# A change to a kernel

A Trainium2 kernel in raw Bass. Each change is traced through the code before it is run; then its result is given, and at the end why.

## The inputs

The reference program's inputs, by name, type and shape:

~~~text
L0_attn_x: float32 [8, 512, 256]
L0_attn_wq: float32 [64, 256]
L0_attn_wk: float32 [64, 256]
L0_attn_wv: float32 [64, 256]
L0_attn_wo: float32 [256, 64]
L0_ffn_gate_w: float32 [8, 256]
L0_ffn_wg: float32 [8, 256, 352]
L0_ffn_wu: float32 [8, 256, 352]
L0_ffn_wd: float32 [8, 352, 256]
L0_ffn_swg: float32 [256, 704]
L0_ffn_swu: float32 [256, 704]
L0_ffn_swd: float32 [704, 256]
L1_attn_Wq: float32 [256, 256]
L1_attn_bq: float32 [256]
L1_attn_Wk: float32 [256, 256]
L1_attn_bk: float32 [256]
L1_attn_Wv: float32 [256, 256]
L1_attn_bv: float32 [256]
L1_attn_Wp: float32 [256, 256]
L1_attn_bp: float32 [256]
L1_ffn_W1: float32 [8, 256, 1024]
L1_ffn_W2: float32 [8, 1024, 256]
L1_ffn_Wg: float32 [256, 8]
L1_ffn_bg: float32 [8]
~~~

## The kernel

This version passes the check below. Parts that the changes do not touch are left out, as marked.

~~~python
from contextlib import ExitStack
import concourse.bass as bass
from concourse import mybir
F32 = mybir.dt.float32
F32R = mybir.dt.float32r
BF16 = mybir.dt.bfloat16
I32 = mybir.dt.int32
ALU = mybir.AluOpType
ACT = mybir.ActivationFunctionType
AX = mybir.AxisListType
P = 128
B, N, E = 8, 512, 256
TPB = N // P
NT = B * TPB
EC = E // P
D0 = 64
NX = 8
TOP = (2, 1)
INTER = 352
SI = 704
HID = 1024
NBLK = (NT * TOP[0] + NX - 1, NT * TOP[1] + NX - 1)
NBLK0, NBLK1 = NBLK
H, DH = 16, 16
G = 4
NG = H // G
ROWS_H = 3 * DH
ROWS_S, ROWS_T = 2 * ROWS_H, 2 * ROWS_H + 4
SLOTS = 4
EPS = 1e-5
MASKED = -3.0e38
DC = 3
IC = [P, P, INTER - 2 * P]
SC = [P] * 5 + [SI - 5 * P]
NC = len(SC)
HC = HID // P
CH = 4
PACE, LEAD, LAST_STAGE = 3, 10, 10
MIX_STEPS = LEAD + NC * B + 2
ROUTED_AT = PACE * (B - 1) + LAST_STAGE + 1
NU = B * NG
UNIT = 2 * TPB
BATCH = UNIT * NG
FIRST_STEP, LAST_STEP = -48, BATCH * (B - 1) + 76
AGAIN_AT = 14
def due(step, k):
    b, rest = divmod(step - k, PACE)
    return [b] if rest == 0 and 0 <= b < B else []
def chunk(step, k):
    n = step - LEAD - k
    return [divmod(n, NC)] if 0 <= n < NC * B else []
def unit(step, first, n):
    u, i = divmod(step - first, UNIT)
    return [(u, i)] if 0 <= u < NU and i < n else []
def batch(step, first, n=1):
    b, i = divmod(step - first, BATCH)
    return [(b, i)] if 0 <= b < B and i < n else []
def spread(step, at):
    return [(b, n) for n, first in enumerate(at) for b, _ in batch(step, first)]
def qk_due(step):
    return spread(step, (-13, -10, 3, 6))
def v_due(step):
    return spread(step, (-12, -4, 4, 12))
def residual_due(step):
    return spread(step, (58, 62))
def values_due(step):
    return [(u, 0) for u, _ in unit(step, 21, 1)] + [(u, 1) for u, _ in unit(step, 25, 1)]
def window(i):
    return max(i - 1, 0) * P, min(i + 2, TPB) * P
def norm_numbers():
    number = {}
    for step in range(MIX_STEPS):
        for k, norm in ((7, 1), (0, 0)):
            for b in due(step, k):
                number[norm, b] = len(number)
    for step in range(FIRST_STEP, LAST_STEP):
        for first, norm in ((63, 3), (-27, 2)):
            for b, _ in batch(step, first):
                number[norm, b] = len(number)
    return number
NORM = norm_numbers()
def build(nc, a, out):
    ctx = ExitStack()
    with ctx:
        def sb(name, shape, dt=F32):
            return ctx.enter_context(nc.sbuf_tensor(name, shape, dt))
        def sem(name):
            return ctx.enter_context(nc.semaphore(name))
        X = sb("X", [P, NT, E])
        ARENA = 32768
        arena_at = nc.sbuf_base
        arena = sb("arena", [P, ARENA])
        def over(name, word, shape, dt):
            return nc.alloc_sbuf_tensor_at(name, shape, dt, offset=arena_at + 4 * word)
        kz = over("kz", 17408, [P, SLOTS, G, N], F32R)
        qT = over("qT", 25600, [P, SLOTS, G // 2, N], F32R)
# ... lines 97 to 102 left out
        before = sb("before", [P, P])
# ... lines 104 to 131 left out
        normed = [nc.dram_tensor(f"normed{l}", [NT * P, E], F32, kind="Internal").ap() for l in range(2)]
        resid = nc.dram_tensor("resid", [NT * P, E], F32, kind="Internal").ap()
        results = nc.dram_tensor("results", [NBLK0 * P, E], F32, kind="Internal").ap()
        strips = nc.dram_tensor("strips", [2, 2, H // 2, 3, DH, N], F32, kind="Internal").ap()
        psum = ctx.enter_context(nc.psum_tensor("psum", [P, 8, 512], F32))
# ... lines 137 to 216 left out
        sil0_made, hsil_made, h_made, tokens_made, part_made = (
            sem(n) for n in ("sil0_made", "hsil_made", "h_made", "tokens_made", "part_made"))
        (pads_zeroed, key_pads_made, pads_made, moe_added, bias_added, v_made, hi_made, lo_made, max_T_made,
         mx_made, maxima_made, p_exped, p_masked, less_made, shift_made, oT_made, rec_made, o_made, oT2_made, proj_added) = (
            sem(n) for n in (
                "pads_zeroed", "key_pads_made", "pads_made", "moe_added", "bias_added", "v_made", "hi_made", "lo_made",
                "max_T_made", "mx_made", "maxima_made", "p_exped", "p_masked", "less_made", "shift_made", "oT_made", "rec_made",
                "o_made", "oT2_made", "proj_added"))
# ... lines 225 to 297 left out
        def fill(e, key, bk):
            if bk in in_bank:
                e.wait_ge(*emptied(*in_bank[bk]))
            fills[bk] += 1
            in_bank[bk], bank_of[key], done[key] = key, bk, (bank_full[bk], fills[bk])
        turns = {}
        def next_of(ring):
            n = turns.get(ring, 0)
            turns[ring] = n + 1
            return ring[n % len(ring)]
        def qk_number(b, c, i):
            return 4 * b + 2 * c + i
        PLACED, KEPT = 3, 3
        A_RING, H_RING = (6, 7), ((2, 3), (4, 5))
        S_RING, AGAIN, O_BANK, M_RING = (0, 1, 2), (3, 4), 5, (6, 7)
        def xn_slot(norm, b):
            return NORM[norm, b] % 2
        def norm_number(norm, b):
            return NORM[norm, b] - 2 * B
        def kept_before(norm, b):
            n = NORM[norm, b]
            return sum(k % 2 == n % 2 and k < n for (m, _), k in NORM.items() if m in (1, 3))
        HOT_AT, SLOTS_AT, SLOT_AT, EXPERT_AT = (17, 48), (33, 59), (39, 62), (42, 65)
        PIECES_BEFORE = (0, TOP[0] * NT // CH)
        COUNTS_STEP, PIECES_STEP = 8, 16
        ROUTE_AT, INVERT_AT = (2048, 4096), (0, 0)
        V_NAMES = ("lg", "sc", "eq", "cand", "hot0", "hot1", "tot", "incl")
        def route_tiles(l):
            return {n: carve(work, ROUTE_AT[l] + 256 * i, NT, NX) for i, n in enumerate(V_NAMES)}
# ... lines 327 to 335 left out
        def pe_turn_batch(e, norm, b, ring):
            s = xn_slot(norm, b)
            e.wait_ge(xn_made, NORM[norm, b] + 1)
            for c in range(EC):
                bk = next_of(ring)
                fill(e, ("turn", norm, b, c), bk)
                for t in range(TPB):
                    m = e.transpose(psum[:, bk, t * P:(t + 1) * P], xn[:, s, t, c * P:(c + 1) * P], ident[:, :])
                m.then_inc(bank_full[bk], 1)
        def pe_gate(e, l, b, src, norm, ring):
            e.wait_ge(xnT_act, NORM[norm, b] + 1)
            e.wait_ge(xnT_dve, NORM[norm, b] + 1)
            bk = next_of(ring)
            fill(e, ("gate", l, b), bk)
            for t in range(TPB):
                for c in range(EC):
                    m = e.matmul(psum[:, bk, t * NX:(t + 1) * NX], src[:, c, t * P:(t + 1) * P], w_gate[:, l, c, :],
                                 start=(c == 0), stop=(c == EC - 1))
            m.then_inc(bank_full[bk], 1)
# ... lines 355 to 381 left out
        def pe_fold(e, b):
            bk = next_of(A_RING)
            fill(e, ("fold", b), bk)
            e.wait_ge(en_made, b + 1)
            e.matmul(psum[0:D0, bk, 0:E], en_sb[0:D0, b % 2, :], w_o, start=True, stop=True).then_inc(bank_full[bk], 1)
# ... lines 387 to 412 left out
        def pe_shared_down(e, b, c):
# ... lines 414 to 418 left out
            for t in range(TPB):
                m = e.matmul(psum[:, t // 2, (t % 2) * E:(t % 2 + 1) * E], aT_s[0:w, q, t * P:(t + 1) * P], sdn[0:w, c, :],
                             start=(c == 0 and t % 2 == 0), stop=(c == NC - 1 and t % 2 == 1), skip_group_check=True)
                if c == NC - 1 and t % 2 == 1:
                    m.then_inc(bank_full[t // 2], 1)
                elif c < NC - 1 and t == TPB - 1:
                    m.then_inc(aTs_read, 1)
        def pe_counts(e, l, ring, chosen):
            bk = next_of(ring)
            fill(e, ("counts", l), bk)
            e.wait_ge(route_step, HOT_AT[l])
            flat = chosen.rearrange("p t x -> p (t x)")
            e.matmul(psum[:, bk, 0:256], before[:, :], flat, start=True, stop=True)
            e.matmul(psum[:, bk, 256:512], ones[:, :], flat, start=True, stop=True).then_inc(bank_full[bk], 1)
        def pe_piece(e, l, n, ring):
# ... lines 434 to 440 left out
            for t in range(CH):
                m = e.matmul(psum[:, bk, 0:3 * NBLK[l]], hot_r[n % 4][:, t, :],
                             hot_b[n % 4][:, t, :, :].rearrange("p k b -> p (k b)"),
                             start=(n == 0 and t == 0), stop=(n == last and t == CH - 1))
            if n == last:
                m.then_inc(bank_full[bk], 1)
# ... lines 447 to 477 left out
        def pe_turn_rows(e, l, b, xs, bk):
            fill(e, ("rows", l, b), bk)
            e.wait_ge(rows_got[b % 3], 16 * (b // 3 + 1 + (ROWS_BEFORE[b % 3] if l else 0)))
            for c in range(EC):
                m = e.transpose(psum[:, bk, c * P:(c + 1) * P], xs[:, b % 3, c * P:(c + 1) * P], ident[:, :])
            m.then_inc(bank_full[bk], 1)
        ROWS_BEFORE = [len(range(i, NBLK0, 3)) for i in range(3)]
# ... lines 485 to 525 left out
        def pe_scores(e, u, i, half):
            slot = u % SLOTS
            lo_key, hi_key = window(i)
            w = hi_key - lo_key
            if i == 0 and half == 0:
                e.wait_ge(qk_placed[slot], 16 * PLACED * (u // SLOTS + 1))
            for k in range(2):
                hd = 2 * half + k
                if k == 0 or w > 2 * P:
                    bk = next_of(S_RING)
                    fill(e, ("scores", u, i, hd), bk)
                    at = 0
                else:
                    at = w
                    bank_of["scores", u, i, hd] = bk
                    done["scores", u, i, hd] = done["scores", u, i, hd - 1]
                    in_bank[bk] = ("scores", u, i, hd)
                m = e.matmul(psum[:, bk, at:at + w], qT[0:ROWS_S, slot, half, i * P:(i + 1) * P],
                             kz[0:ROWS_S, slot, hd, lo_key:hi_key], start=True, stop=True)
                if k == 1 or w > 2 * P:
                    m.then_inc(bank_full[bk], 1)
        def pe_again(e, u, j, half):
            slot = u % SLOTS
            lo_q, hi_q = window(j)
            w = hi_q - lo_q
            if j == 0 and half == 0:
                e.wait_ge(max_placed, 16 * 2 * (u + 1))
            for k in range(2):
                hd = 2 * half + k
                if w > 2 * P:
                    bk, at = AGAIN[k], 0
                else:
                    bk, at = AGAIN[half], w * k
                if k == 0 or w > 2 * P:
                    fill(e, ("again", u, j, hd), bk)
                else:
                    bank_of["again", u, j, hd], done["again", u, j, hd] = bk, done["again", u, j, hd - 1]
                m = e.matmul(psum[:, bk, at:at + w], kz[0:ROWS_T, slot, hd, j * P:(j + 1) * P],
                             qT[0:ROWS_T, slot, half, lo_q:hi_q], start=True, stop=True)
                if k == 1 or w > 2 * P:
                    m.then_inc(bank_full[bk], 1)
        def pe_maxima(e, u):
            bk = next_of(M_RING)
            fill(e, ("maxima", u), bk)
            e.wait_ge(maxima_made, 2 * (u + 1))
            for t in range(TPB):
                m = e.transpose(psum[0:2 * G, bk, t * P:(t + 1) * P],
                                max_parts[:, t, :, :].rearrange("p h s -> p (h s)").bitcast(F32), ident[:, :])
            m.then_inc(bank_full[bk], 1)
        def pe_values(e, u, j):
            b, g = divmod(u, NG)
            lo, hi = window(j)
            if j == 0:
                fill(e, ("values", u), O_BANK)
            e.wait_ge(v_made, TPB * b + j + 1)
            e.wait_ge(p_masked, u * TPB + j + 1)
            for hh in range(G):
                m = e.matmul(psum[32 * hh:32 * hh + 32, O_BANK, lo:hi], v32[:, b % 2, j, G * g + hh, :],
                             pT[:, j, hh, 0:hi - lo], start=(j == 0), stop=(j == TPB - 1), skip_group_check=True)
            if j < TPB - 1:
                m.then_inc(pT_read, 1)
            else:
                m.then_inc(bank_full[O_BANK], 1)
        def pe_out_rows(e, u):
            bk = next_of(M_RING)
            fill(e, ("o", u), bk)
            e.wait_ge(oT_made, u + 1)
            for t in range(TPB):
                m = e.transpose(psum[:, bk, t * P:(t + 1) * P], oT[:, t * P:(t + 1) * P], ident[:, :])
            m.then_inc(bank_full[bk], 1)
        def pe_qk(e, b, c, i):
            xs = NORM[2, b] % 2
            if c == 0 and i == 0:
                e.wait_ge(xnT_act, NORM[2, b] + 1)
                e.wait_ge(xnT_dve, NORM[2, b] + 1)
                if b == 0:
                    e.wait_ge(wc_loaded, 16 * 2)
            bk = next_of(M_RING)
            fill(e, ("qk", b, c, i), bk)
            n0 = (1 - i) * E + c * P
            for k in range(EC):
                m = e.matmul(psum[:, bk, :], w_qkv[:, k, n0:n0 + P], xnT[:, xs, k, :], start=(k == 0), stop=(k == EC - 1))
            m.then_inc(bank_full[bk], 1)
        def pe_v(e, b, t):
            xs = NORM[2, b] % 2
            bk = next_of(M_RING)
            fill(e, ("v", b, t), bk)
            for k in range(EC):
                m = e.matmul(psum[:, bk, 0:E], xnT[:, xs, k, t * P:(t + 1) * P], w_qkv[:, k, 2 * E:3 * E],
                             start=(k == 0), stop=(k == EC - 1))
            m.then_inc(bank_full[bk], 1)
        def pe_project(e, b, c):
            bk = next_of(M_RING)
            fill(e, ("project", b, c), bk)
            e.wait_ge(o_made, NG * (b + 1))
            for t in range(TPB):
                m = e.transpose(psum[:, bk, t * P:(t + 1) * P], o[:, t, c * P:(c + 1) * P], ident[:, :])
            m.then_inc(bank_full[bk], 1)
        def pe_residual(e, b, half):
            bk = next_of(M_RING)
            fill(e, ("residual", b, half), bk)
            e.wait_ge(oT2_made, 2 * (b + 1))
            for t in (2 * half, 2 * half + 1):
                for c in range(EC):
                    m = e.matmul(psum[:, bk, (t % 2) * E:(t % 2 + 1) * E], oT2[:, c, t * P:(t + 1) * P], w_p[:, c, :],
                                 start=(c == 0), stop=(c == EC - 1))
            m.then_inc(bank_full[bk], 1)
        def pe_attention(e):
            for s in range(FIRST_STEP, LAST_STEP):
                for u, i in unit(s, 0, UNIT):
                    pe_scores(e, u, *divmod(i, 2))
                for u, i in unit(s, AGAIN_AT, UNIT):
                    pe_again(e, u, *divmod(i, 2))
                for u, i in values_due(s):
                    pe_values(e, u, 2 * i)
                    pe_values(e, u, 2 * i + 1)
                for u, _ in unit(s, 28, 1):
                    pe_out_rows(e, u)
                for b, t in qk_due(s):
                    pe_qk(e, b, *divmod(t, 2))
                for b, t in v_due(s):
                    pe_v(e, b, t)
                for b, _ in batch(s, -17):
                    pe_turn_batch(e, 2, b, M_RING)
                for b, _ in batch(s, 55):
                    pe_project(e, b, 0)
                    pe_project(e, b, 1)
                for b, half in residual_due(s):
                    pe_residual(e, b, half)
                for b, _ in batch(s, 71):
                    pe_turn_batch(e, 3, b, M_RING)
                for b, _ in batch(s, 74):
                    pe_gate(e, 1, b, xnT[:, NORM[3, b] % 2, :, :], 3, M_RING)
                for u, _ in unit(s, UNIT, 1):
                    pe_maxima(e, u)
        def pe_route1(e):
            pe_counts(e, 1, M_RING, chosen1)
            for n in range(TOP[1] * NT // CH):
                pe_piece(e, 1, n, M_RING)
        def pe_experts1(e):
            e.wait_ge(route_step, EXPERT_AT[1])
            for s in range(NBLK1 + 5):
                b = s - 5
                if b >= 0:
                    fill(e, ("down1", b), 7)
                    e.wait_ge(aT_made[1], 2 * (b + 1))
                    x = e.value_load(blk_expert[0:1, 1, b:b + 1], min_val=0, max_val=NX - 1)
                    for c in range(HC):
                        m = e.matmul(psum[:, 7, 0:E], hT1[:, b % 2, c * P:(c + 1) * P], w2[:, bass.ds(x, 1), c, :],
                                     start=(c == 0), stop=(c == HC - 1))
                    m.then_inc(bank_full[7], 1)
                b = s - 4
                if 0 <= b < NBLK1:
                    e.wait_ge(h_made, b + 1)
# ... lines 680 to 705 left out
        def _(e):
            pe_mix(e)
            pe_experts0(e)
            pe_attention(e)
            pe_route1(e)
            pe_experts1(e)
        def act_turned(e, norm, b, dst):
            e.wait_ge(*done["turn", norm, b, 0])
            e.activation(dst, psum[:, bank_of["turn", norm, b, 0], :], ACT.Copy).then_inc(xnT_act, 1)
        def xnT_free(e, norm, b):
            before_it = [k for k, n in NORM.items() if n == NORM[norm, b] - 2]
            if norm == 0 and b >= 2:
                e.wait_ge(*done["q0", b - 2])
            if norm in (2, 3) and before_it[0][0] == 2:
                e.wait_ge(*done["v", before_it[0][1], TPB - 1])
                e.wait_ge(*done["qk", before_it[0][1], EC - 1, 1])
            if norm in (2, 3) and before_it[0][0] == 3:
                e.wait_ge(*done["gate", 1, before_it[0][1]])
        def act_mix(e):
# ... lines 725 to 766 left out
        def act_turned_rows(e, l, b, xsT):
            if b >= 2:
                e.wait_ge(*done["up0" if l == 0 else "up1", b - 2, 1])
            e.wait_ge(*done["rows", l, b])
            e.activation(xsT[:, b % 2, :], psum[:, bank_of["rows", l, b], 0:E], ACT.Copy).then_inc(xsT_made[l], 1)
        def act_experts0(e):
            e.wait_ge(s_added, B)
            for s in range(NBLK0 + 5):
                b = s - 3
                if 0 <= b < NBLK0:
                    if b >= 2:
                        e.wait_ge(*done["h0", b - 2])
                    e.wait_ge(*done["up0", b, 0])
                    e.activation(hsil[:, b % 2, :], psum[:, bank_of["up0", b, 0], 0:INTER],
                                 ACT.Silu).then_inc(sil0_made, 1)
                b = s - 2
                if 0 <= b < NBLK0:
                    act_turned_rows(e, 0, b, xsT0)
        def act_attention(e):
            e.wait_ge(*done["down0", NBLK0 - 1])
            for s in range(FIRST_STEP, LAST_STEP):
                for u, i in unit(s, AGAIN_AT, UNIT):
                    act_exp(e, u, *divmod(i, 2))
                for u, i in values_due(s):
                    if i == 1:
                        if u > 0:
                            e.wait_ge(*done["o", u - 1])
                        e.wait_ge(*done["values", u])
                        e.activation(oT, psum[:, O_BANK, :], ACT.Copy).then_inc(oT_made, 1)
                for b, t in qk_due(s):
                    act_high(e, b, *divmod(t, 2))
                for b, _ in batch(s, -17):
                    xnT_free(e, 2, b)
                    act_turned(e, 2, b, xnT[:, NORM[2, b] % 2, 0, :])
                for b, _ in batch(s, 55):
                    act_projected(e, b, 0)
                    act_projected(e, b, 1)
                for b, _ in batch(s, 71):
                    xnT_free(e, 3, b)
                    act_turned(e, 3, b, xnT[:, NORM[3, b] % 2, 0, :])
                for u, _ in unit(s, UNIT, 1):
                    act_maxima(e, u)
                for first, norm in ((-25, 2), (65, 3)):
                    for b, t in batch(s, first, TPB):
                        act_norm(e, norm, b, t)
        def act_norm(e, norm, b, t):
            n, s = NORM[norm, b], xn_slot(norm, b)
            if t == 0:
                e.wait_ge(shift_made, norm_number(norm, b) + 1)
                last = [k for k, m in NORM.items() if m == n - 2][0]
                e.wait_ge(*done["turn", *last, EC - 1])
                e.wait_ge(normed_kept[s], 16 * kept_before(norm, b))
            i = b * TPB + t
            m = e.activation(xn[:, s, t, :], X[:, i, :], ACT.Identity, bias=shift[:, i:i + 1], scale=rstd[:, i:i + 1])
            if t == TPB - 1:
                m.then_inc(xn_made, 1)
        def act_exp(e, u, j, half):
            w = window(j)[1] - window(j)[0]
            if half == 0 and u == 0 and j == 0:
                e.wait_ge(moe_added, 2 * TPB)
            if half == 0 and u > 0:
                if j < TPB - 1:
                    e.wait_ge(pT_read, (u - 1) * (TPB - 1) + j + 1)
                else:
                    e.wait_ge(*done["values", u - 1])
            bk = bank_of["again", u, j, 2 * half]
            for i in range(2):
                e.wait_ge(*done["again", u, j, 2 * half + i])
            if w > 2 * P:
                src = psum[:, bk:bk + 2, 0:w]
            else:
                src = psum[:, bk, :].rearrange("p (h n) -> p h n", h=2)
            e.activation(pT[:, j, 2 * half:2 * half + 2, 0:w], src, ACT.Exp, scale=1.0 / E ** 0.5).then_inc(p_exped, 1)
        def act_maxima(e, u):
            if u > 0:
                e.wait_ge(max_placed, 16 * 2 * u)
            e.wait_ge(*done["maxima", u])
            e.activation(max_T[0:2 * G, :], psum[0:2 * G, bank_of["maxima", u], :], ACT.Copy).then_inc(max_T_made, 1)
        def act_projected(e, b, c):
            if c == 0 and b > 0:
                e.wait_ge(*done["residual", b - 1, 1])
            e.wait_ge(*done["project", b, c])
            e.activation(oT2[:, c, :], psum[:, bank_of["project", b, c], :], ACT.Copy).then_inc(oT2_made, 1)
        def act_high(e, b, c, i):
            if EC * b + c > 0:
                e.wait_ge(strips_kept[i], 16 * KEPT * (EC * b + c))
            if qk_number(b, c, i) == 0:
                e.wait_ge(bias_loaded, 16 * 4)
            e.wait_ge(*done["qk", b, c, i])
            e.activation(hi[:, i, :], psum[:, bank_of["qk", b, c, i], :], ACT.Identity,
                         bias=b_qk[:, i, c:c + 1]).then_inc(hi_made, 1)
        def act_experts1(e):
            for s in range(NBLK1 + 5):
                b = s - 3
                if 0 <= b < NBLK1:
                    if b >= 2:
                        e.wait_ge(*done["h1", b - 2, 1])
                    e.wait_ge(*done["up1", b, 1])
                    first = bank_of["up1", b, 0]
                    e.activation(h1[:, b % 2, :], psum[:, first:first + 2, :].rearrange("p a n -> p (a n)"),
                                 ACT.Gelu_apprx_tanh).then_inc(h_made, 1)
                b = s - 2
# ... lines 869 to 871 left out
        def _(e):
            act_mix(e)
            act_experts0(e)
            act_attention(e)
            act_experts1(e)
        n_stats = [0]
        def dve_stats(e, t):
            n = n_stats[0]
            n_stats[0] += 1
            e.bn_stats(stats[:, t % (2 * TPB), :], X[:, t, :]).then_inc(stats_made, 1)
        def dve_scale(e, norm, b):
            ts = range(b * TPB, (b + 1) * TPB)
            n = NORM[norm, b]
            e.wait_ge(stats_made, n_stats[0])
            for t in ts:
                m = e.bn_aggr(mv[:, t, :], stats[:, t % (2 * TPB), :])
            m.then_inc(mv_made, 1)
            e.wait_ge(mv_made, n + 1)
            s = slice(b * TPB, (b + 1) * TPB)
            if norm >= 2:
                e.tensor_scalar(less[:, s], mv[:, s, 0], -1.0, None, ALU.mult).then_inc(less_made, 1)
            e.tensor_scalar(veps[:, s], mv[:, s, 1], EPS, None, ALU.add).then_inc(veps_made, 1)
# ... lines 894 to 907 left out
        def dve_turned(e, norm, b, dst):
            e.wait_ge(*done["turn", norm, b, 1])
            e.tensor_copy(dst, psum[:, bank_of["turn", norm, b, 1], :]).then_inc(xnT_dve, 1)
        def dve_gate(e, l, b):
            e.wait_ge(*done["gate", l, b])
            e.tensor_copy(logits[:, b * TPB:(b + 1) * TPB, :],
                          psum[:, bank_of["gate", l, b], 0:TPB * NX].rearrange("p (t x) -> p t x", x=NX)
                          ).then_inc(logits_made, 1)
# ... lines 916 to 925 left out
        def dve_mix(e):
            dve_consts(e)
            finder = dve_find(e, 0)
            for s in range(MIX_STEPS):
# ... lines 930 to 943 left out
                for b in due(s, 7):
                    e.wait_ge(a_added, 2 * (b + 1))
                    for t in range(TPB):
                        dve_stats(e, b * TPB + t)
                    dve_scale(e, 1, b)
                for b in due(s, 6):
# ... lines 950 to 977 left out
                for b in due(s, 0):
                    e.wait_ge(x_loaded[b], 16)
                    for t in range(TPB):
                        dve_stats(e, b * TPB + t)
                    dve_scale(e, 0, b)
                if s >= ROUTED_AT:
# ... lines 984 to 988 left out
        def dve_route(e, l):
# ... lines 990 to 994 left out
            def then(instruction):
                n_route[0] += 1
                instruction.then_inc(route_step, 1)
                e.wait_ge(route_step, n_route[0])
# ... lines 999 to 1060 left out
            cmp = carve(work, at + 256 * 3, NX, NT)
            n_x, upto, first = small[:, 8, 0:NX], small[:, 9, 0:NX], small[:, 10, 0:NX]
            then(e.tensor_tensor(
                cmp, blk_first[:, :].rearrange("p (o t) -> p o t", o=1).broadcast_to([P, NX, NT]),
# ... lines 1065 to 1071 left out
            yield
            then(e.tensor_tensor(first, upto, n_x, ALU.subtract))
            yield
            then(e.tensor_scalar(first, first, float(P), None, ALU.mult))
            yield
            then(e.tensor_tensor(tot, tot, first.rearrange("p (x o) -> p x o", o=1).broadcast_to([P, NX, NT]), ALU.add))
            yield
            slot = carve(work, at + 256 * 7, NT, NX)
# ... lines 1080 to 1101 left out
        def dve_invert(e, l):
# ... lines 1103 to 1105 left out
            for i in range(2):
                stored = sum(n % 2 == i for (m, _), n in NORM.items() if m == 1 or (l == 1 and m == 3))
                e.wait_ge(normed_kept[i], 16 * stored)
            for j in range(top):
# ... lines 1110 to 1118 left out
                for q in range(NT // CH):
                    n = j * (NT // CH) + q
                    s = n % 4
                    ts = slice(q * CH, (q + 1) * CH)
                    spread = lambda v, w: v.rearrange("p (t o) -> p t o", o=1).broadcast_to([P, CH, w])
                    repeat = lambda v: v.rearrange("p (o n) -> p o n", o=1).broadcast_to([P, CH, v.shape[1]])
                    if n >= 4:
                        e.wait_ge(pieces_read, PIECES_BEFORE[l] - l + n - 3)
                    e.tensor_tensor(hot_r[s], repeat(count[:, :]), spread(part[:, 2, ts], P), ALU.is_equal)
                    e.tensor_tensor(hot_b[s][:, :, 2, :], repeat(blk_no[:, 0:nblk]), spread(part[:, 3, ts], nblk),
                                    ALU.is_equal).then_inc(hot_made, 1)
                    e.wait_ge(hot_made, PIECES_BEFORE[l] + n + 1)
                    e.tensor_tensor(hot_b[s][:, :, 0, :], hot_b[s][:, :, 2, :], spread(count[:, ts], nblk), ALU.mult)
                    e.tensor_scalar(hot_b[s][:, :, 1, :], hot_b[s][:, :, 2, :], row_no[:, 0:1], None,
                                    ALU.mult).then_inc(pieces_made, 1)
# ... lines 1134 to 1154 left out
        def dve_find(e, l):
            yield from dve_route(e, l)
            yield from dve_invert(e, l)
# ... lines 1158 to 1169 left out
                        e.wait_ge(*done["down0", b - 2])
                    e.wait_ge(*done["h0", b])
                    e.tensor_copy(aT0[:, b % 2, 0:2 * P], psum[:, bk, 0:2 * P])
                    e.tensor_copy(aT0[0:IC[2], b % 2, 2 * P:3 * P], psum[0:IC[2], bk, 2 * P:3 * P]).then_inc(aT_made[0], 1)
                b = s - 3
                if 0 <= b < NBLK0:
                    e.wait_ge(sil0_made, b + 1)
                    e.wait_ge(*done["up0", b, 1])
                    e.tensor_tensor(hsil[:, b % 2, :], hsil[:, b % 2, :], psum[:, bank_of["up0", b, 1], 0:INTER],
                                    ALU.mult).then_inc(hsil_made, 1)
        def dve_attention(e):
            e.wait_ge(*done["down0", NBLK0 - 1])
            for s in range(FIRST_STEP, LAST_STEP):
                for u, _ in unit(s, UNIT, 1):
                    dve_maxima(e, u)
                for u, i in unit(s, 0, UNIT):
                    t, half = divmod(i, 2)
                    dve_mask(e, u, t, 2 * half)
                    dve_mask(e, u, t, 2 * half + 1)
                for u, _ in unit(s, 28, 1):
                    dve_out_rows(e, u)
                for b, t in qk_due(s):
                    dve_low(e, b, *divmod(t, 2))
                for b, t in v_due(s):
                    dve_v(e, b, t)
                for b, _ in batch(s, -17):
                    xnT_free(e, 2, b)
                    dve_turned(e, 2, b, xnT[:, NORM[2, b] % 2, 1, :])
                for b, half in residual_due(s):
                    dve_residual(e, b, half)
                for b, _ in batch(s, 71):
                    xnT_free(e, 3, b)
                    dve_turned(e, 3, b, xnT[:, NORM[3, b] % 2, 1, :])
                for b, _ in batch(s, 74):
                    dve_gate(e, 1, b)
                for b, i in spread(s, range(-42, -42 + 4 * TPB, 2)):
                    t, j = b * TPB + i // 2, i % 2
                    dve_add_fetched(e, t, j)
                    if j == 1:
                        e.wait_ge(moe_added, 2 * t + 2)
                        dve_stats(e, t)
                for b, i in residual_due(s):
                    e.wait_ge(proj_added, 2 * b + i + 1)
                    for t in (2 * i, 2 * i + 1):
                        dve_stats(e, b * TPB + t)
                for first, norm in ((-27, 2), (63, 3)):
                    for b, _ in batch(s, first):
                        dve_scale(e, norm, b)
        def got_slot(t, j):
            if t < TPB:
                return first_got[:, 2 * t + j, :], gathered[2 * t + j], 16
            k = 2 * (t - TPB) + j
            return c_got[:, k % 4, :], gathered[k % 4], 16 * (k // 4 + 2)
        def dve_add_fetched(e, t, j):
            src, got, n = got_slot(t, j)
            if j == 0:
                e.wait_ge(s_added, t // TPB + 1)
            else:
                e.wait_ge(moe_added, 2 * t + 1)
            e.wait_ge(got, n)
            e.scalar_tensor_tensor(X[:, t, :], src, top_w[:, j, t:t + 1], X[:, t, :], ALU.mult,
                                   ALU.add).then_inc(moe_added, 1)
        def dve_v(e, b, t):
            if t == 0:
                e.wait_ge(pads_made, 1)
                if b >= 2:
                    e.wait_ge(*done["values", NG * (b - 2) + NG - 1])
                if b == 0:
                    e.wait_ge(bias_loaded, 16 * 4)
            e.wait_ge(*done["v", b, t])
            e.tensor_tensor(v32[:, b % 2, t, :, 0:DH], heads(psum[:, bank_of["v", b, t], 0:E]), heads(b_v[:, :]),
                            ALU.add).then_inc(v_made, 1)
        def dve_low(e, b, c, i):
            e.wait_ge(hi_made, qk_number(b, c, i) + 1)
            e.scalar_tensor_tensor(lo[:, i, :], psum[:, bank_of["qk", b, c, i], :], b_qk[:, i, c:c + 1],
                                   hi[:, i, :].bitcast(F32), ALU.add, ALU.subtract).then_inc(lo_made, 1)
        def dve_mask(e, u, i, hd):
            b, g = divmod(u, NG)
            lo_key, hi_key = window(i)
            w, off, n = hi_key - lo_key, i * P - lo_key, (u * TPB + i) * G + hd
            at = w * (hd % 2) if w <= 2 * P else 0
            if n >= 2:
                e.wait_ge(mx_made, n - 1)
            e.wait_ge(*done["scores", u, i, hd])
            e.tensor_tensor_reduce(
                masked[:, n % 2, 0:w], psum[:, bank_of["scores", u, i, hd], at:at + w], mask[:, P - off:P - off + w], 1.0,
                MASKED, ALU.add, ALU.max, mx[:, b % 2, i, G * g + hd:G * g + hd + 1]).then_inc(mx_made, 1)
# ... lines 1257 to 1266 left out
        def dve_out_rows(e, u):
            b, g = divmod(u, NG)
            v = psum[:, bank_of["o", u], :].rearrange("p (t h f) -> p t h f", t=TPB, h=G)
            if g == 0 and b > 0:
                e.wait_ge(*done["project", b - 1, 1])
            if u > 0:
                e.wait_ge(o_made, u)
            e.wait_ge(*done["o", u])
            e.reciprocal(rec, v[:, :, :, DH]).then_inc(rec_made, 1)
            e.wait_ge(rec_made, u + 1)
            e.tensor_tensor(o[:, :, G * DH * g:G * DH * (g + 1)].rearrange("p t (h d) -> p t h d", h=G), v[:, :, :, 0:DH],
                            rec.rearrange("p t (h i) -> p t h i", i=1).broadcast_to([P, TPB, G, DH]),
                            ALU.mult).then_inc(o_made, 1)
        def dve_residual(e, b, half):
            t0 = b * TPB + 2 * half
            e.wait_ge(bias_added, b + 1)
            e.wait_ge(*done["residual", b, half])
            e.tensor_tensor(X[:, t0:t0 + 2, :].rearrange("p t c -> p (t c)"), X[:, t0:t0 + 2, :].rearrange("p t c -> p (t c)"),
                            psum[:, bank_of["residual", b, half], :], ALU.add).then_inc(proj_added, 1)
# ... lines 1286 to 1328 left out
        def pool_scale(e, norm, b):
            s = slice(b * TPB, (b + 1) * TPB)
            e.wait_ge(veps_made, NORM[norm, b] + 1)
            e.tensor_tensor(rstd[:, s], veps[:, s], minus_half[:, s], ALU.pow).then_inc(rstd_made, 1)
            if norm >= 2:
                e.wait_ge(less_made, norm_number(norm, b) + 1)
                e.wait_ge(rstd_made, NORM[norm, b] + 1)
                e.tensor_tensor(shift[:, s], less[:, s], rstd[:, s], ALU.mult).then_inc(shift_made, 1)
        def pool_rows(e, l, b, xs):
            if b >= 3:
                e.wait_ge(*done["rows", l, b - 3])
            e.indirect_dma_start(out=xs[:, b % 3, :], out_offset=None, in_=normed[l],
                                 in_offset=bass.IndirectOffsetOnAxis(ap=token_of[:, l, b:b + 1], axis=0)
                                 ).then_inc(rows_got[b % 3], 16)
        def pool_experts0(e):
            e.wait_ge(tokens_made, 1)
            for s in (B - 2, B - 1):
                e.wait_ge(*done["energy", s])
            for i in range(2):
                e.wait_ge(normed_kept[i], 16 * sum(n % 2 == i for (m, _), n in NORM.items() if m == 1))
            for b in range(NBLK0):
                pool_rows(e, 0, b, xs0)
                if b % 4 == 0 and 0 < b <= 4 * SLOTS:
                    pool_key_pads(e, b // 4 - 1, b)
        def pool_fetch(e, t, j):
            dst, got, _ = got_slot(t, j)
            if t == 0 and j == 0:
                for i in range(3):
                    e.wait_ge(result_kept[i], 16 * len(range(i, NBLK0, 3)))
                e.wait_ge(*done["down0", NBLK0 - 1])
            n = 2 * t + j
            if t >= TPB and n - 2 * TPB >= 4:
                e.wait_ge(moe_added, n - 3)
            e.indirect_dma_start(out=dst, out_offset=None, in_=results,
                                 in_offset=bass.IndirectOffsetOnAxis(ap=slot_of[:, j, t:t + 1], axis=0)
                                 ).then_inc(got, 16)
        def pool_key_pads(e, i, b):
            if i == 0:
                for bk in (0, 1):
                    e.wait_ge(*done["y", B - 1, bk])
                e.wait_ge(*done["gate", 0, B - 1])
            ones_at = kz[ROWS_S:ROWS_T, i, :, :]
            e.wait_ge(rows_got[b % 3], 16 * (b // 3 + 1))
            e.memset(kz[0:ROWS_S, i, :, :].bitcast(F32), 0.0)
            e.memset(ones_at.bitcast(F32), 1.0).then_inc(pads_zeroed, 1)
            e.wait_ge(pads_zeroed, i + 1)
            e.affine_select(out=ones_at[:, 0::2, :], in_=ones_at[:, 0::2, :].bitcast(F32), compare_op=ALU.is_ge, fill=0.0, base=1,
                            pattern=[[0, G // 2], [0, N]], channel_multiplier=-1)
            e.affine_select(out=ones_at[:, 1::2, :], in_=ones_at[:, 1::2, :].bitcast(F32), compare_op=ALU.is_ge, fill=0.0, base=-2,
                            pattern=[[0, G // 2], [0, N]], channel_multiplier=1).then_inc(key_pads_made, 1)
            e.wait_ge(key_pads_made, i + 1)
        def pool_value_pads(e):
            e.memset(v32[:, :, :, :, DH + 1:], 0.0)
            e.memset(v32[:, :, :, :, DH:DH + 1], 1.0).then_inc(pads_made, 1)
        def pool_attention(e):
            for s in range(FIRST_STEP, LAST_STEP):
                for b, _ in batch(s, -20):
                    t0 = b * TPB
                    e.wait_ge(xn_made, NORM[2, b] + 1)
                    if b == 0:
                        e.wait_ge(bias_loaded, 16 * 4)
                    e.tensor_tensor(X[:, t0:t0 + TPB, :], X[:, t0:t0 + TPB, :],
                                    b_p[:, :].rearrange("p (o c) -> p o c", o=1).broadcast_to([P, TPB, E]),
                                    ALU.add).then_inc(bias_added, 1)
                for u, j in [(u, i // 2) for u, i in unit(s, AGAIN_AT, UNIT) if i % 2 == 1]:
                    w = window(j)[1] - window(j)[0]
                    e.wait_ge(p_exped, (u * TPB + j + 1) * 2)
                    if j > 0:
                        m = e.affine_select(out=pT[:, j, :, 0:P], in_=pT[:, j, :, 0:P], compare_op=ALU.is_ge, fill=0.0,
                                            base=0, pattern=[[0, G], [1, P]], channel_multiplier=-1)
                    if j < TPB - 1:
                        m = e.affine_select(out=pT[:, j, :, w - P:w], in_=pT[:, j, :, w - P:w], compare_op=ALU.is_ge,
                                            fill=0.0, base=0, pattern=[[0, G], [-1, P]], channel_multiplier=1)
                    m.then_inc(p_masked, 1)
                for b, i in spread(s, range(FIRST_STEP, FIRST_STEP + 4 * TPB, 2)):
                    pool_fetch(e, b * TPB + i // 2, i % 2)
                if s == -22:
                    pool_value_pads(e)
                for first, norm in ((-27, 2), (63, 3)):
                    for b, _ in batch(s, first):
                        pool_scale(e, norm, b)
        def pool_experts1(e):
            e.wait_ge(tokens_made, 2)
            e.wait_ge(resid_kept, 16 * B)
            for i in range(2):
                e.wait_ge(normed_kept[i], 16 * sum(n % 2 == i for (m, _), n in NORM.items() if m in (1, 3)))
            for s in range(NBLK1 + 5):
                b = s - 5
                if b >= 0:
                    e.wait_ge(y_made[1], b + 1)
                    e.indirect_dma_start(out=out_rows,
                                         out_offset=bass.IndirectOffsetOnAxis(ap=token_out[:, b:b + 1], axis=0),
                                         in_=y1[:, b % 3, :], in_offset=None, bounds_check=NT * P - 1,
                                         oob_is_err=False).then_inc(out_kept[b % 3], 16)
                b = s - 2
                if 0 <= b < NBLK1:
                    if b >= 4:
                        e.wait_ge(y_made[1], b - 3)
                    e.indirect_dma_start(out=xr1[:, b % 4, :], out_offset=None, in_=resid,
                                         in_offset=bass.IndirectOffsetOnAxis(ap=token_of[:, 1, b:b + 1], axis=0)
                                         ).then_inc(xrow_got[b % 4], 16)
                if s < NBLK1:
                    pool_rows(e, 1, s, xs1)
# ... lines 1432 to 1440 left out
        def sp_normed(e, l, b):
            norm = (1, 3)[l]
            s = xn_slot(norm, b)
            e.wait_ge(xn_made, NORM[norm, b] + 1)
            e.dma_start(normed[l].rearrange("(b t p) c -> p b t c", p=P, t=TPB)[:, b, :, :],
                        xn[:, s, :, :]).then_inc(normed_kept[s], 16)
        def sp_keep(e, b, c, i):
            m = EC * b + c
            if m >= 2:
                for u in (2 * m - 4, 2 * m - 3):
                    e.wait_ge(qk_placed[u % SLOTS], 16 * PLACED * (u // SLOTS + 1))
            e.wait_ge(hi_made, qk_number(b, c, i) + 1)
            e.wait_ge(lo_made, qk_number(b, c, i) + 1)
            for part, src in enumerate(((hi, hi, lo), (hi, lo, hi))[i]):
                e.dma_start(strips[m % 2, i, :, part, :, :], src[:, i, :].bitcast(F32)).then_inc(strips_kept[i], 16)
        def sp_place(e, u):
            slot, m, h0 = u % SLOTS, u // 2, G * (u % 2)
            if u == 0:
                e.wait_ge(key_pads_made, SLOTS)
            if u >= SLOTS:
                e.wait_ge(*done["again", u - SLOTS, TPB - 1, G - 1])
            for i in range(2):
                e.wait_ge(strips_kept[i], 16 * KEPT * (m + 1))
            keys, queries = (strips[m % 2, i, h0:h0 + G] for i in range(2))
            for k in range(2):
                e.dma_start(kz[ROWS_H * k:ROWS_H * (k + 1), slot, k::2, :].bitcast(F32),
                            keys[k::2].rearrange("q s d n -> (s d) q n")).then_inc(qk_placed[slot], 16)
            e.dma_start(qT[0:ROWS_S, slot, :, :].bitcast(F32),
                        queries.rearrange("(q k) s d n -> (k s d) q n", k=2)
                        ).then_inc(qk_placed[slot], 16)
        def sp_place_maxima(e, u):
            e.wait_ge(max_T_made, u + 1)
            for half in range(G // 2):
                e.dma_start(qT[ROWS_S:ROWS_T, u % SLOTS, half, :].bitcast(F32), max_T[4 * half:4 * half + 4, :].bitcast(F32)).then_inc(max_placed, 16)
# ... lines 1475 to 1495 left out
                e.dma_start(wd0[0:IC[c], :, c, :],
                            a["wd"][:, c * P:c * P + IC[c], :].rearrange("x p n -> p x n")).then_inc(wd0_loaded, 16)
            for b in range(B):
                sp_normed(e, 0, b)
            for b in range(B - 4, B):
                e.wait_ge(*done["out", b, 1])
            e.dma_start(w_qkv, a["wqkvT"].rearrange("(c p) n -> p c n", p=P)).then_inc(wc_loaded, 16)
            e.dma_start(w_p, a["wpT"].rearrange("(c p) n -> p c n", p=P)).then_inc(wc_loaded, 16)
        @block.sync
        def _(e):
            sp_mix(e)
            for b in range(NBLK0):
                e.wait_ge(y_made[0], b + 1)
                e.dma_start(results[b * P:(b + 1) * P, :], y0[:, b % 3, :]).then_inc(result_kept[b % 3], 16)
            for s in range(FIRST_STEP, LAST_STEP):
                for u, _ in unit(s, -UNIT, 1):
                    sp_place(e, u)
                for b, t in qk_due(s - 1):
                    sp_keep(e, b, *divmod(t, 2))
                for u, _ in unit(s, UNIT, 1):
                    sp_place_maxima(e, u)
                for b, _ in batch(s, 63):
                    e.wait_ge(proj_added, 2 * (b + 1))
                    e.dma_start(resid.rearrange("(b t p) c -> p b t c", p=P, t=TPB)[:, b, :, :],
                                X[:, b * TPB:(b + 1) * TPB, :]).then_inc(resid_kept, 16)
                for b, _ in batch(s, 69):
                    sp_normed(e, 1, b)
                for step, xs in ((14, (0,)), (18, tuple(range(1, NX - 1))), (40, (NX - 1,))):
                    if s == UNIT * NU + step:
                        for x in xs:
                            sp_expert(e, x)
            for i in range(3):
                e.wait_ge(out_kept[i], 16 * len(range(i, NBLK1, 3)))
def kernel(**inputs):
    import numpy as np
    import concourse.bacc as bacc
    from concourse.bass_utils import run_bass_kernel_spmd
    g = {k: np.asarray(v) for k, v in inputs.items()}
    arrays = {
        "x": g["L0_attn_x"],
        "wkvT": np.concatenate([g["L0_attn_wk"], g["L0_attn_wv"]]).T,
        "wqT": g["L0_attn_wq"].T,
        "woT": g["L0_attn_wo"].T,
        "gate0T": g["L0_ffn_gate_w"].T,
        "wg": g["L0_ffn_wg"], "wu": g["L0_ffn_wu"], "wd": g["L0_ffn_wd"],
# ... lines 1541 to 1548 left out
    aps = {k[3:]: nc.dram_tensor(k, v.shape, mybir.dt.from_np(v.dtype), kind="ExternalInput").ap()
           for k, v in arrays.items()}
    out = nc.dram_tensor("out", arrays["in_x"].shape, F32, kind="ExternalOutput").ap()
# ... lines 1552 to 1554 left out
~~~

## The check

Each version is built for the chip and then run in the instruction-level simulator with its race detector on. The run must end, and the outputs must be finite and agree with the reference within bounds. A version can fail by a data race, a semaphore race, a deadlock, NaN or inf, wrong values, a read of memory that it has not written, or a refusal by the build. The simulator fills memory that was never written with NaN and refuses most reads of bytes that still belong to an earlier tile.

## Change 1, to the kernel above

~~~diff
--- before.py
+++ after.py
@@ -41,7 +41,7 @@
 NU = B * NG
 UNIT = 2 * TPB
 BATCH = UNIT * NG
-FIRST_STEP, LAST_STEP = -48, BATCH * (B - 1) + 76
+FIRST_STEP, LAST_STEP = -58, BATCH * (B - 1) + 81
 AGAIN_AT = 14
 def due(step, k):
     b, rest = divmod(step - k, PACE)
@@ -60,9 +60,11 @@
 def qk_due(step):
     return spread(step, (-13, -10, 3, 6))
 def v_due(step):
-    return spread(step, (-12, -4, 4, 12))
+    return spread(step, (-12, -8, 0, 8))
 def residual_due(step):
     return spread(step, (58, 62))
+ADD_AT, STATS_AT = (-54, -52, -50, -47, -46, -45, -42, -38), (-50, -46, -42, -34)
+FETCH_AHEAD = 4
 def values_due(step):
     return [(u, 0) for u, _ in unit(step, 21, 1)] + [(u, 1) for u, _ in unit(step, 25, 1)]
 def window(i):
@@ -74,7 +76,7 @@
             for b in due(step, k):
                 number[norm, b] = len(number)
     for step in range(FIRST_STEP, LAST_STEP):
-        for first, norm in ((63, 3), (-27, 2)):
+        for first, norm in ((67, 3), (-26, 2)):
             for b, _ in batch(step, first):
                 number[norm, b] = len(number)
     return number
@@ -636,6 +638,8 @@
                     pe_scores(e, u, *divmod(i, 2))
                 for u, i in unit(s, AGAIN_AT, UNIT):
                     pe_again(e, u, *divmod(i, 2))
+                for u, _ in unit(s, UNIT + 1, 1):
+                    pe_maxima(e, u)
                 for u, i in values_due(s):
                     pe_values(e, u, 2 * i)
                     pe_values(e, u, 2 * i + 1)
@@ -645,19 +649,17 @@
                     pe_qk(e, b, *divmod(t, 2))
                 for b, t in v_due(s):
                     pe_v(e, b, t)
-                for b, _ in batch(s, -17):
+                for b, _ in batch(s, -18):
                     pe_turn_batch(e, 2, b, M_RING)
                 for b, _ in batch(s, 55):
                     pe_project(e, b, 0)
                     pe_project(e, b, 1)
                 for b, half in residual_due(s):
                     pe_residual(e, b, half)
-                for b, _ in batch(s, 71):
+                for b, _ in batch(s, 74):
                     pe_turn_batch(e, 3, b, M_RING)
-                for b, _ in batch(s, 74):
+                for b, _ in batch(s, 79):
                     pe_gate(e, 1, b, xnT[:, NORM[3, b] % 2, :, :], 3, M_RING)
-                for u, _ in unit(s, UNIT, 1):
-                    pe_maxima(e, u)
         def pe_route1(e):
             pe_counts(e, 1, M_RING, chosen1)
             for n in range(TOP[1] * NT // CH):
@@ -787,7 +789,7 @@
             for s in range(FIRST_STEP, LAST_STEP):
                 for u, i in unit(s, AGAIN_AT, UNIT):
                     act_exp(e, u, *divmod(i, 2))
-                for u, i in values_due(s):
+                for u, i in values_due(s - 1):
                     if i == 1:
                         if u > 0:
                             e.wait_ge(*done["o", u - 1])
@@ -795,18 +797,18 @@
                         e.activation(oT, psum[:, O_BANK, :], ACT.Copy).then_inc(oT_made, 1)
                 for b, t in qk_due(s):
                     act_high(e, b, *divmod(t, 2))
-                for b, _ in batch(s, -17):
+                for b, _ in batch(s, -18):
                     xnT_free(e, 2, b)
                     act_turned(e, 2, b, xnT[:, NORM[2, b] % 2, 0, :])
                 for b, _ in batch(s, 55):
                     act_projected(e, b, 0)
                     act_projected(e, b, 1)
-                for b, _ in batch(s, 71):
+                for b, _ in batch(s, 74):
                     xnT_free(e, 3, b)
                     act_turned(e, 3, b, xnT[:, NORM[3, b] % 2, 0, :])
-                for u, _ in unit(s, UNIT, 1):
+                for u, _ in unit(s, UNIT + 1, 1):
                     act_maxima(e, u)
-                for first, norm in ((-25, 2), (65, 3)):
+                for first, norm in ((-24, 2), (69, 3)):
                     for b, t in batch(s, first, TPB):
                         act_norm(e, norm, b, t)
         def act_norm(e, norm, b, t):
@@ -1186,33 +1188,32 @@
                     t, half = divmod(i, 2)
                     dve_mask(e, u, t, 2 * half)
                     dve_mask(e, u, t, 2 * half + 1)
-                for u, _ in unit(s, 28, 1):
+                for u, _ in unit(s, 29, 1):
                     dve_out_rows(e, u)
-                for b, t in qk_due(s):
+                for b, t in qk_due(s - 1):
                     dve_low(e, b, *divmod(t, 2))
-                for b, t in v_due(s):
+                for b, t in v_due(s - 1):
                     dve_v(e, b, t)
                 for b, _ in batch(s, -17):
                     xnT_free(e, 2, b)
                     dve_turned(e, 2, b, xnT[:, NORM[2, b] % 2, 1, :])
-                for b, half in residual_due(s):
+                for b, half in residual_due(s - 1):
                     dve_residual(e, b, half)
-                for b, _ in batch(s, 71):
+                for b, _ in batch(s, 75):
                     xnT_free(e, 3, b)
                     dve_turned(e, 3, b, xnT[:, NORM[3, b] % 2, 1, :])
-                for b, _ in batch(s, 74):
+                for b, _ in batch(s, 80):
                     dve_gate(e, 1, b)
-                for b, i in spread(s, range(-42, -42 + 4 * TPB, 2)):
-                    t, j = b * TPB + i // 2, i % 2
-                    dve_add_fetched(e, t, j)
-                    if j == 1:
-                        e.wait_ge(moe_added, 2 * t + 2)
-                        dve_stats(e, t)
-                for b, i in residual_due(s):
+                for b, i in spread(s, STATS_AT):
+                    e.wait_ge(moe_added, 2 * (b * TPB + i) + 2)
+                    dve_stats(e, b * TPB + i)
+                for b, i in spread(s, ADD_AT):
+                    dve_add_fetched(e, b * TPB + i // 2, i % 2)
+                for b, i in spread(s, (60, 66)):
                     e.wait_ge(proj_added, 2 * b + i + 1)
                     for t in (2 * i, 2 * i + 1):
                         dve_stats(e, b * TPB + t)
-                for first, norm in ((-27, 2), (63, 3)):
+                for first, norm in ((-26, 2), (67, 3)):
                     for b, _ in batch(s, first):
                         dve_scale(e, norm, b)
         def got_slot(t, j):
@@ -1357,7 +1358,7 @@
                     e.wait_ge(result_kept[i], 16 * len(range(i, NBLK0, 3)))
                 e.wait_ge(*done["down0", NBLK0 - 1])
             n = 2 * t + j
-            if t >= TPB and n - 2 * TPB >= 4:
+            if t >= TPB:
                 e.wait_ge(moe_added, n - 3)
             e.indirect_dma_start(out=dst, out_offset=None, in_=results,
                                  in_offset=bass.IndirectOffsetOnAxis(ap=slot_of[:, j, t:t + 1], axis=0)
@@ -1400,11 +1401,11 @@
                         m = e.affine_select(out=pT[:, j, :, w - P:w], in_=pT[:, j, :, w - P:w], compare_op=ALU.is_ge,
                                             fill=0.0, base=0, pattern=[[0, G], [-1, P]], channel_multiplier=1)
                     m.then_inc(p_masked, 1)
-                for b, i in spread(s, range(FIRST_STEP, FIRST_STEP + 4 * TPB, 2)):
+                for b, i in spread(s + FETCH_AHEAD, ADD_AT):
                     pool_fetch(e, b * TPB + i // 2, i % 2)
                 if s == -22:
                     pool_value_pads(e)
-                for first, norm in ((-27, 2), (63, 3)):
+                for first, norm in ((-26, 2), (67, 3)):
                     for b, _ in batch(s, first):
                         pool_scale(e, norm, b)
         def pool_experts1(e):
@@ -1512,13 +1513,13 @@
                     sp_place(e, u)
                 for b, t in qk_due(s - 1):
                     sp_keep(e, b, *divmod(t, 2))
-                for u, _ in unit(s, UNIT, 1):
+                for u, _ in unit(s, UNIT + 1, 1):
                     sp_place_maxima(e, u)
                 for b, _ in batch(s, 63):
                     e.wait_ge(proj_added, 2 * (b + 1))
                     e.dma_start(resid.rearrange("(b t p) c -> p b t c", p=P, t=TPB)[:, b, :, :],
                                 X[:, b * TPB:(b + 1) * TPB, :]).then_inc(resid_kept, 16)
-                for b, _ in batch(s, 69):
+                for b, _ in batch(s, 73):
                     sp_normed(e, 1, b)
                 for step, xs in ((14, (0,)), (18, tuple(range(1, NX - 1))), (40, (NX - 1,))):
                     if s == UNIT * NU + step:
~~~

### Trace

1. The hunks, in order.
- FIRST_STEP/LAST_STEP become -58 and 32*7+81 = 305.
- `v_due` becomes (-12,-8,0,8). ADD_AT, STATS_AT and FETCH_AHEAD are new.
- `norm_numbers`: norm 3 moves to 67, norm 2 to -26.
- PE: maxima at UNIT+1 (M_RING banks 6,7), turn 2 at -18, turn 3 at 74, gate at 79.
- ACT: oT copy one step later; turns at -18 and 74; maxima at UNIT+1; norms at -24 and 69.
- DVE: out_rows at 29; low, v and residual one step later; turn 3 at 75; gate at 80; stats split from adds; residual stats at (60,66); scale at -26/67.
- Pool: the fetch waits on `moe_added` for every t >= TPB; fetch runs 4 steps ahead of the add; scale moves.
- SP: place_maxima at UNIT+1, normed store at 73.

2. Numbering. Norm 2 falls at -26, 6, 38, 70, 102...; norm 3 at 67, 99.... Order: n2b0, n2b1, n2b2, n3b0, n2b3, n3b1, and so on to n2b7 (198), n3b5, n3b6, n3b7. Do the counters increment in that order? veps on DVE: 67 then 70. xnT_act: n3b0 at 74, n2b3 at 78. xnT_dve: 75 then 79. Each agrees with NORM.

3. xn_made at ACT step 72 needs care, since the two ranges now meet. n2b3 runs t=0..3 at 72..75 and n3b0 at 69..72. The `(-24, 2)` entry comes first, so n2b3 t=0 is issued before n3b0 t=3. The increment sits on `t == TPB - 1`, hence n3b0 still increments first (72) and n2b3 at 75. Relative numbers 3 and 4 take different xn slots. The early wait is `shift_made`, from Pool step 70, fed by DVE step 70 and by adds ending at -38+96 = 58; none needs n3b0's xn. No cycle here.

4. Stats. Tile adds finish at -52, -47, -45, -38; stats run at -50, -46, -42, -34 behind `e.wait_ge(moe_added, 2 * (b * TPB + i) + 2)`. Each waited add is earlier in the DVE stream, even though stats precede adds within a step. The last stat precedes scale at -26. Slot reuse (t % 8): n3 of batch b uses 60..67+32b; n2 of b+2 uses 14..38+32b, of b+4 starts at 78+32b. They do not interleave. Residual adds run at 59 and 63, stats at 60 and 66, scale at 67.

5. Fetch semaphores. Fetch n=8 now runs at -54+32-4 = -26, ahead of Pool's scale and `xn_made` wait. It shares gathered[0] with n=0. Could both be in flight, letting the wait for 16 be met by mixed increments? The Trainium skill's DMA page warns of precisely that. The line `if t >= TPB: e.wait_ge(moe_added, n - 3)` requires 5 for n=8, so add 0 has consumed its count first. For n=12 it requires 9, which is add 8, the previous user of c_got slot 0. For n=63 it requires 60, which is add 59, again n-4. Both the count and the buffer reuse are covered.

6. Could that wait stall Pool against DVE? Fetch steps versus needed adds, within a batch: i=4 at -50 needs add 0 (-54); i=7 at -42 needs add 3 (-47); next batch i=0 at -26 needs add 4 (-46); i=3 at -19 needs add 7 (-38). The needed add is always an earlier step, and each add needs a fetch four steps back. It drains. First-batch fetches start at s=-58, so the range includes them.

7. PE ring. The steady order mod 32: v 0, max 1, qk 3, o 4, qk 6, v 8, max 9, turn3 10,10, o 12, turn2 14,14, gate 15, max 17, qk 19, o 20, v 20, qk 22, project 23,23, v 24, max 25, residual 26, o 28, residual 30. A fill waits for the use two earlier. DVE empties one step later, behind masks of that step, so a cycle needs a fill in the same step as its predecessor-but-one. Tight cases: qk 19 is emptied at DVE 20 and blocks v at 20; scores 20 are issued first in PE step 20, so mask 20 can finish. Likewise qk 22 and the second project at 23. t2a at 14 (ACT 14) blocks gate 15. Startup drops events and widens the gaps. No three fills share a step. The body of `emptied` is left out.

8. xnT reuse. n2b3 replaces n2b2: `xnT_free` waits for v at 72 and qk at 70, with the turn at 78. n3b1 replaces n3b0: gate at 79, turn at 106. n3b6 replaces n2b7, waiting on its v and qk. PE gate at 79 waits xnT_act and xnT_dve (74, 75). Closed.

9. The oT copy at 26+8u waits for o of u-1 (PE 20+8u); o of u at 28+8u waits `oT_made`; values u+1 fill O_BANK at 29+8u, after that copy. The later v copies (last at 9) still precede values at 21, which wait `v_made`. For b=2, dve_v waits values u=3, PE step 49, and runs at 53.

10. Maxima. DVE makes them at 8+8u, PE, ACT and SP handle them at 9+8u, and pe_again needs `max_placed` at 14+8u. ACT waits for the previous pair of DMAs before it overwrites max_T. The SP order of place(u+2) before place_maxima(u) is as in the old step; place(u+2) waits again(u-2), ending at 5+8u. No cycle.

11. First users: does act_exp overwrite fetched rows? It waits `moe_added` 8, reached at DVE -38. `pool_value_pads` at -22 still follows scale at -26.

12. Tail. Last gate: PE 303, DVE 304; the range ends at 304 inclusive. One order flips on SP: expert NX-1 is at 256+40 = 296, while sp_normed(1,7) moves from 293 to 297. If sp_expert waited for that store's `normed_kept`, SP would block itself. Its body is left out, so this remains open. Waiting on PE's last turn (298) or gate (303) would be harmless, since neither needs an SP instruction after 296.

13. Weighing: no printed line yields a cycle, a mixed semaphore or an unordered access. The riskiest new access is the early gather into c_got with its shared `gathered` semaphore, closed by the widened `moe_added` wait. The residual doubt is the SP order at 296/297. The forecast is that the version passes.

Verdict before the run: it passes the check (chance of passing: 66 in 100).

### Result

The version passed the check. It also gave the right result on a Trainium2 chip.

## Why change 1 passed

A near version failed with a semaphore race:

~~~text
SemaphoreRace: DVE (I-19527) waits for semaphore $146 gathered0 >= 16, which can be met by Pool (I-22912) (incremented it to 16) and also by Pool (I-22936) (incremented it to 32): on hardware the wait may pass after either.
~~~

From that version to this one:

~~~diff
--- before.py
+++ after.py
@@ -1359,5 +1359,5 @@
                 e.wait_ge(*done["down0", NBLK0 - 1])
             n = 2 * t + j
-            if t >= TPB and n - 2 * TPB >= 4:
+            if t >= TPB:
                 e.wait_ge(moe_added, n - 3)
             e.indirect_dma_start(out=dst, out_offset=None, in_=results,
~~~

The place most easily broken is the shared semaphore `gathered[0]`. `got_slot` returns it for add 0 with count 16, and for add 8 (k = 0) with `16 * (k // 4 + 2)` = 32.

`FETCH_AHEAD = 4` moves fetch 8 to step -54 + 32 - 4 = -26. There `pool_fetch` stands before that step's `pool_scale`, and before the `xn_made` wait at -20. With the old condition `n - 2 * TPB >= 4`, fetches 8 to 11 had no `moe_added` wait of their own. Fetches 9 to 11 (steps -24, -22 and -19) still stand behind the `veps_made` wait of `pool_scale` at -26, so fetch 8 alone was left without a wait on DVE. The message shows this: DVE's wait for gathered0 >= 16 can be met by either Pool increment, to 16 or to 32. By the counts in `got_slot`, these are add 0 and fetches 0 and 8.

`if t >= TPB:` now makes fetch 8 wait for `moe_added` 5, so adds 0 to 4 are done first. Fetches 9 to 11 wait for 6 to 8.

In the kernel before the change the narrower condition was harmless: fetch 8 stood at -16, behind Pool's `veps_made` wait at -27 and its `xn_made` wait at -20, both downstream of batch 0's adds.

The rule comes from the message. The Trainium skill's DMA page agrees: two DMAs in flight on one semaphore can fill a count before the first has landed. The near version on a chip: not run.

The trace in hindsight. The forecast was right. Step 5 decided it: fetch 8 at -26, its semaphore shared with fetch 0, and the required count of 5. Step 6 showed that the wait cannot stall, since each needed add lies in an earlier step.

The recounted values agree, among them the norm order, the ring order mod 32, the `xnT_free` waits and the tail steps 296, 297 and 303.

Steps 7, 10 and 12 touch left-out bodies (`emptied`, `dve_maxima`, `sp_expert`). The result settles step 12's doubt about `sp_expert` standing ahead of the last `sp_normed`: the run ended, in the simulator and on the chip.

To carry over. When a fetch is moved earlier and its semaphore also serves an earlier fetch, check that the issuing queue still waits for the earlier fetch to land or for its consumer. A guard that skips the first ring uses may have relied on an unrelated wait that the move leaves behind.
